# A change to a kernel

A Trainium2 kernel in raw Bass. Each change is traced through the code before it is run; then its result is given, and at the end why.

## The inputs

The reference program's inputs, by name, type and shape:

~~~text
x: float32 [16, 256, 256]
ctx_1024: float32 [16, 256, 256]
mask_1x1xSxS2_ik0: int32 [1, 1, 256, 256]
L0_xattn_Wq: float32 [256, 256]
L0_xattn_bq: float32 [256]
L0_xattn_Wk: float32 [256, 256]
L0_xattn_bk: float32 [256]
L0_xattn_Wv: float32 [256, 256]
L0_xattn_bv: float32 [256]
L0_xattn_Wo: float32 [256, 256]
L0_xattn_bo: float32 [256]
L0_ffn_W_r: float32 [256, 256]
L0_ffn_W_k: float32 [256, 256]
L0_ffn_W_v: float32 [256, 256]
L0_ffn_mu_r: float32 [256]
L0_ffn_mu_k: float32 [256]
L1_xattn_Wq: float32 [256, 256]
L1_xattn_bq: float32 [256]
L1_xattn_Wk: float32 [256, 256]
L1_xattn_bk: float32 [256]
L1_xattn_Wv: float32 [256, 256]
L1_xattn_bv: float32 [256]
L1_xattn_Wo: float32 [256, 256]
L1_xattn_bo: float32 [256]
L1_ffn_router_w: float32 [256, 8]
L1_ffn_router_b: float32 [8]
L1_ffn_W1: float32 [8, 256, 1024]
L1_ffn_b1: float32 [8, 1024]
L1_ffn_W2: float32 [8, 1024, 256]
L1_ffn_b2: float32 [8, 256]
~~~

## The kernel

This version passes the check below. Parts that the changes do not touch are left out, as marked.

~~~python
from contextlib import ExitStack
import numpy as np
import concourse.bass as bass
from concourse import mybir
F32 = mybir.dt.float32
BF16 = mybir.dt.bfloat16
F32R = mybir.dt.float32r
I32 = mybir.dt.int32
U32 = mybir.dt.uint32
ALU = mybir.AluOpType
ACT = mybir.ActivationFunctionType
AX = mybir.AxisListType
P = 128
B, S, D = 16, 256, 256
H = 16
DK = D // H
QT = S // P
NT = B * QT
KC = D // P
HC = P // DK
G = 4
E, FF = 8, 1024
FC = FF // P
R = 2 * P
RT = R // P
SLOT_TILES = (2 * B * S + E * (R - 1)) // R
# ... lines 27 to 33 left out
def keep_rows(dve, kit, tiles, upd, xnew, stats, aggr, x_ready, i):
    n = upd.shape[1]
    dve.tensor_tensor(xnew[:, :, :], kit.x[:, tiles, :], upd[:, :, :], ALU.add).then_inc(x_ready, 1)
    dve.wait_ge(x_ready, 3 * i + 1)
    for t in range(n):
        last = dve.bn_stats(stats[:, t, :], xnew[:, t, :])
    last.then_inc(x_ready, 1)
    dve.wait_ge(x_ready, 3 * i + 2)
    dve.tensor_scalar(kit.x[:, tiles, :], xnew[:, :, :], 1.0, None, ALU.mult)
    for t in range(n):
        last = dve.bn_aggr(aggr[:, t, :], stats[:, t, :])
    last.then_inc(x_ready, 1)
    dve.wait_ge(x_ready, 3 * i + 3)
    dve.tensor_scalar(kit.mv[:, tiles, :], aggr[:, :, :], 1.0, None, ALU.mult)
class Split:
    def __init__(self, nc, ctx, name, parts_d, part_of_pair, zero=None):
        def sb(n, shape, dt=BF16):
            return ctx.enter_context(nc.sbuf_tensor(f"{name}_{n}", shape, dt))
        def sem(n):
            return nc.alloc_semaphore(f"{name}_{n}")
        self.parts_d, self.part_of_pair = parts_d, part_of_pair
        if zero is not None:
            self.zero = zero
            self.whole = sb("whole", [P, KC, S], F32)
# ... lines 58 to 60 left out
        self.rest = sb("rest", [P, KC, S], F32)
        self.parts = sb("parts", [P, 2, 3, KC, S])
        self.stacked = sb("stacked", [PAIRS * DK, 2, H, S])
        self.parting, self.parted = sem("parting"), sem("parted")
        self.written, self.stacks = [sem("written0"), sem("written1")], [sem("stack0"), sem("stack1")]
    def take(self, act, b, ps, bias):
        if not isinstance(b, int) or b > 0:
            act.wait_ge(self.parted, b)
        for c in range(KC):
            last = act.activation(self.whole[:, c, :], ps[:, c, :], ACT.Identity, bias=bias[:, c:c + 1])
        last.then_inc(self.taken, 1)
    def split(self, eng, b, par):
        high, middle, low = (self.parts[:, par, j, :, :] for j in range(3))
        eng.wait_ge(self.taken, b + 1)
        if not isinstance(b, int) or b >= 2:
            eng.wait_ge(self.written[par], (b - par) * 8)
        eng.tensor_tensor(high, self.whole[:, :, :], self.zero[:, 0:1].unsqueeze(2).to_broadcast([P, KC, S]), ALU.add)\
# ... lines 78 to 83 left out
    def free_parts(self, eng, b, par):
        if not isinstance(b, int) or b >= 2:
# ... lines 86 to 98 left out
    def take_middle(self, act, b, par):
        act.wait_ge(self.rested, b + 1)
        act.activation(self.parts[:, par, 1, :, :], self.rest[:, :, :], ACT.Copy).then_inc(self.middles, 1)
# ... lines 102 to 105 left out
    def stack(self, sp, b, par):
# ... lines 107 to 110 left out
        rows = self.parts_d[par].rearrange("j (d h) t -> j d h t", h=H)
        i = 0
        for n in (3, 2, 1):
            j = self.part_of_pair[i]
            src = rows[j:j + 1, :, :, :].to_broadcast([n, DK, H, S]) if self.part_of_pair is K_PART else rows[j:j + n, :, :, :]
# ... lines 116 to 119 left out
def attend_keys(nc, kit, d):
    U = H // 2
    n4 = NT // 4
    PARTS = slice(0, n4), slice(n4, NT)
    with ExitStack() as ctx:
        def sb(name, shape, dt=F32):
            return ctx.enter_context(nc.sbuf_tensor("a_" + name, shape, dt))
        def sem(name):
            return nc.alloc_semaphore("a_" + name)
# ... lines 129 to 131 left out
        all_stats = sb("all_stats", [P, NT, 6])
        added = sb("added", [P, QT, D])
        mask_i = sb("mask_i", [P, QT, S], I32)
        mask_b = sb("mask_b", [P, QT, S], BF16)
        ident_b = sb("ident_b", [P, P], BF16)
        seen = sb("seen", [P, 3, QT])
        rstd = sb("rstd", [P, 2, NT])
        zeros = sb("zeros", [P, D])
        ctxT = sb("ctxT", [P, 2, KC, S])
        centred, xn = sb("centred", [P, QT, D]), sb("xn", [P, QT, D])
        xnT = sb("xnT", [P, KC, S])
# ... lines 143 to 145 left out
        pr = sb("pr", [P, 2, 4, S])
        prT = sb("prT", [P, 2, 2, QT, S])
        oT = sb("oT", [P, 2, H // G, S])
        rden = sb("rden", [P, QT, H])
        on = sb("on", [P, QT, D])
        onT = sb("onT", [P, KC, S])
# ... lines 152 to 154 left out
        ps_step = ctx.enter_context(nc.psum_tensor("a_ps_step", [P, 512], F32))
        ps_o = ctx.enter_context(nc.psum_tensor("a_ps_o", [P, 512], F32))
        ps_s = ctx.enter_context(nc.psum_tensor("a_ps_s", [P, 2, 2, QT, S], F32))
        ps_t = ctx.enter_context(nc.psum_tensor("a_ps_t", [P, 2, QT, S], F32))
        step4 = ps_step[:, :].rearrange("p (a b) -> p a b", a=2)
        w_in, misc_in, ident_in = sem("w_in"), sem("misc_in"), sem("ident_in")
# ... lines 161 to 166 left out
        centred_ready, xn_ready, xnT_ps, xnT_ready = sem("centred_ready"), sem("xn_ready"), sem("xnT_ps"), sem("xnT_ready")
# ... lines 168 to 174 left out
        y_ps, upd_ready, x_ready = sem("y_ps"), sem("upd_ready"), sem("x_ready")
        block = ctx.enter_context(nc.Block())
        def batches(eng, body):
            body(0, 0, True, False)
            with eng.Fori(1, B - 2, 2) as b:
                body(b, 1, False, False)
                body(b + 1, 0, False, False)
            body(B - 1, 1, False, True)
        @block.sync
        def _(sp):
            def load_x(i):
                sp.dma_start(kit.x[:, n4 * i:n4 * (i + 1), :],
                             d["x"][P * n4 * i:P * n4 * (i + 1), :].rearrange("(t p) c -> p t c", p=P)).then_inc(x_in[i], 16)
            load_x(0)
            for buf, w in ((wk, "wkT"), (wq, "wqT"), (wv, "wvT"), (wo, "woT")):
                sp.dma_start(buf[:, :, :], d[w].rearrange("(c p) n -> p c n", p=P)).then_inc(w_in, 16)
            def load(b, par):
                sp.dma_start(ctxT[:, par, :, :], d["ctxT"][:, bass.ds(b * S, S)].rearrange("(c p) n -> p c n", p=P))\
# ... lines 193 to 202 left out
            with sp.Fori(2, B - 1, 2) as b:
# ... lines 204 to 212 left out
        def _(act):
            act.dma_start(kit.ident[:, :], kit.ident_d).then_inc(ident_in, 16)
            act.dma_start(mask_i[:, :, :], d["mask"].rearrange("(t p) k -> p t k", p=P)).then_inc(misc_in, 16)
            for buf, n in ((bq, "bq"), (bk, "bk"), (bv, "bv")):
                act.dma_start(buf[:, :], d[n]).then_inc(misc_in, 16)
            for t in range(QT):
                act.dma_start(added[:, t, :], d["bo"]).then_inc(misc_in, 16)
# ... lines 220 to 223 left out
            act.wait_ge(misc_in, 16 * (4 + QT))
            def step_xnT(b):
                act.wait_ge(xnT_ps, b + 1)
                act.activation(xnT[:, :, :], step4, ACT.Copy).then_inc(xnT_ready, 1)
            def step_k(b):
                act.wait_ge(k_ps, b + 1)
                k.take(act, b, step4, bk)
            def step_q(b):
                act.wait_ge(q_ps, b + 1)
                q.take(act, b, step4, bq)
# ... lines 234 to 246 left out
            def body(b, par, first, last):
                for u in range(U):
# ... lines 249 to 256 left out
                    if u == 6 and not first:
                        act.wait_ge(onT_ps, b)
                        act.activation(onT[:, :, :], step4, ACT.Copy).then_inc(onT_ready, 1)
                    act.wait_ge(t_ps, 2 * (b * U + u) + 2)
                    act.activation(prT[:, u % 2, 1, :, :], ps_t[:, 1, :, :], ACT.Copy).then_inc(prT_act, 1)
            batches(act, body)
            act.wait_ge(onT_ps, B)
            act.activation(onT[:, :, :], step4, ACT.Copy).then_inc(onT_ready, 1)
        @block.gpsimd
        def _(pool):
# ... lines 267 to 269 left out
            def normalize(b):
                if not isinstance(b, int) or b > 0:
                    pool.wait_ge(xnT_ps, b)
                rows = bass.ds(QT * b, QT)
                pool.tensor_tensor(centred[:, :, :], kit.x[:, rows, :], kit.mv[:, rows, 0:1].to_broadcast([P, QT, D]),
                                   ALU.subtract).then_inc(centred_ready, 1)
                pool.wait_ge(centred_ready, b + 1)
                pool.tensor_tensor(xn[:, :, :], centred[:, :, :],
                                   rstd[:, 0, rows].unsqueeze(2).to_broadcast([P, QT, D]), ALU.mult).then_inc(xn_ready, 1)
# ... lines 279 to 286 left out
            with pool.Fori(2, B - 1, 2) as b:
# ... lines 288 to 292 left out
        def _(dve):
            def statistics(i):
                tiles = range(NT)[PARTS[i]]
                for t in tiles:
                    if t % n4 == 0:
                        dve.wait_ge(x_in[t // n4], 16)
# ... lines 299 to 307 left out
            dve.tensor_copy(ident_b[:, :], kit.ident[:, :]).then_inc(setup, 1)
            dve.wait_ge(sd_ready, 1)
            dve.reciprocal(rstd[:, 0, PARTS[0]], rstd[:, 1, PARTS[0]]).then_inc(setup, 1)
            dve.wait_ge(misc_in, 16 * (4 + QT))
# ... lines 312 to 330 left out
            def maxima(b, u, par):
                n = b * U + u
                if not isinstance(b, int) or n >= 2:
                    dve.wait_ge(pr_ready, 2 * (n - 1))
                for i in range(2):
                    rows = slice(QT * i, QT * (i + 1))
                    dve.wait_ge(s_ps, 2 * n + i + 1)
                    dve.tensor_reduce(mx[:, par, rows], ps_s[:, par, i, :, :], AX.X, ALU.max).then_inc(mx_ready, 1)
                    dve.wait_ge(mx_ready, 2 * n + i + 1)
                    dve.tensor_scalar(nmx[:, par, rows], mx[:, par, rows], -SCALE, None, ALU.mult).then_inc(nmx_ready, 1)
# ... lines 341 to 360 left out
            def body(b, par, first, last):
                for u in range(U):
# ... lines 363 to 377 left out
                    if u == 7 and not first:
                        keep_rows(dve, kit, bass.ds(QT * (b - 1), QT), upd, xnew, stats, aggr, x_ready, b - 1)
            def take_group(group, par):
                dve.tensor_copy(oT[:, par, group, :], ps_o[:, 0:S]).then_inc(oT_ready, 1)
            batches(dve, body)
            dve.wait_ge(o_ps, B * H // G)
            take_group(H // G - 1, 1)
            step_back(B - 1, 0)
            step_back(B - 1, 1)
            step_y(B - 1)
            keep_rows(dve, kit, bass.ds(QT * (B - 1), QT), upd, xnew, stats, aggr, x_ready, B - 1)
        @block.tensor
        def _(pe):
            pe.wait_ge(ident_in, 16)
            pe.wait_ge(w_in, 64)
# ... lines 393 to 396 left out
            def step_xnT(b):
                pe.wait_ge(xn_ready, b + 1)
                for c in range(KC):
                    for t in range(QT):
                        last = pe.transpose(step4[:, c, P * t:P * (t + 1)], xn[:, t, P * c:P * (c + 1)], kit.ident[:, :])
# ... lines 402 to 409 left out
            def step_q(b):
                pe.wait_ge(xnT_ready, b + 1)
                for m in range(KC):
                    last = product(step4[:, m, :], lambda c: wq[:, c, P * m:P * (m + 1)], lambda c: xnT[:, c, :], KC)
# ... lines 414 to 419 left out
            def step_back(b, par, half, bank_free):
                pe.wait_ge(*bank_free)
                pe.wait_ge(oT_ready, b * (H // G) + 2 * half + 2)
                for t in range(QT):
                    for i in range(2):
                        last = pe.transpose(ps_step[:, (2 * t + i) * P:(2 * t + i + 1) * P],
                                            oT[:, par, 2 * half + i, P * t:P * (t + 1)], kit.ident[:, :])
                last.then_inc(back_ps, 1)
            def step_onT(b, bank_free):
                pe.wait_ge(*bank_free)
                pe.wait_ge(on_ready, 2 * b + 2)
                for c in range(KC):
                    for t in range(QT):
                        last = pe.transpose(step4[:, c, P * t:P * (t + 1)], on[:, t, P * c:P * (c + 1)], kit.ident[:, :])
# ... lines 434 to 448 left out
            def turn(b, u, i):
                n = b * U + u
                pe.wait_ge(pr_ready, 2 * n + i + 1)
                if not isinstance(b, int) or n >= 1:
                    pe.wait_ge((prT_dve, prT_act)[i], n)
                for k in range(QT):
                    for t in range(QT):
                        last = pe.transpose(ps_t[:, i, k, P * t:P * (t + 1)],
                                            pr[:, u % 2, 2 * i + t, P * k:P * (k + 1)], kit.ident[:, :])
                last.then_inc(t_ps, 1)
            def values(b, u, par):
# ... lines 460 to 462 left out
                if u % 2 == 0 and (not isinstance(b, int) or n >= 2):
# ... lines 464 to 466 left out
                for k in range(QT):
                    for i in range(2):
                        h = 2 * u + i
                        j = 2 * DK * (h % G)
                        last = pe.matmul(ps_o[j:j + 2 * DK, 0:S], va[:, par, k, h, :], prT[:, u % 2, i, k, :],
# ... lines 472 to 484 left out
            def body(b, par, first, last):
                for u in range(U):
# ... lines 487 to 505 left out
                    for i in range(2):
                        turn(b, u, i)
# ... lines 508 to 518 left out
            values(B - 1, U - 1, 1)
            step_back(B - 1, 1, 0, (upd_ready, B))
            step_back(B - 1, 1, 1, (on_ready, 2 * B - 1))
            step_onT(B - 1, (on_ready, 2 * B))
            step_y(B - 1)
def channel_mix(nc, kit, d):
    with ExitStack() as ctx:
        def sb(name, shape, dt=F32):
            return ctx.enter_context(nc.sbuf_tensor("b_" + name, shape, dt))
        def sem(name):
            return nc.alloc_semaphore("b_" + name)
        def psum(name):
            return ctx.enter_context(nc.psum_tensor("b_" + name, [P, 2, S], F32))
        wr, wk, wv = (sb(n, [P, KC, D]) for n in ("wr", "wk", "wv"))
        mu, rest = sb("mu", [P, 2, KC]), sb("rest", [P, 2, KC])
        rstd = sb("rstd", [P, 2, NT])
        xn = sb("xn", [P, QT, D])
        xT = sb("xT", [P, KC, S + 1])
        part = sb("part", [P, 2, KC, S])
        mix = sb("mix", [P, 2, 2, KC, S])
        kk = sb("kk", [P, KC, S])
# ... lines 540 to 544 left out
        ps_x, ps_r, ps_k, ps_y = (psum(n) for n in ("ps_x", "ps_r", "ps_k", "ps_y"))
        w_in, mu_in = sem("w_in"), sem("mu_in")
        setup, sd_ready = sem("setup"), sem("sd_ready")
        xn_ready, x_ps, xT_ready, part_ready = sem("xn_ready"), sem("x_ps"), sem("xT_ready"), sem("part_ready")
        mixed = sem("mixed")
        k_ps, kk_ready, r_ps, gate_ready = sem("k_ps"), sem("kk_ready"), sem("r_ps"), sem("gate_ready")
        y_ps, upd_ready, x_ready = sem("y_ps"), sem("upd_ready"), sem("x_ready")
        block = ctx.enter_context(nc.Block())
        def batches(eng, body):
            body(0, 0, False)
            with eng.Fori(1, B - 2, 2) as b:
                body(b, 1, False)
                body(b + 1, 0, False)
            body(B - 1, 1, True)
        @block.sync
        def _(sp):
            for i, n in enumerate(("mu_r", "mu_k")):
                sp.dma_start(mu[:, i, :], d[n]).then_inc(mu_in, 16)
            for buf, w in ((wk, "wkT"), (wr, "wrT"), (wv, "wvT")):
                sp.dma_start(buf[:, :, :], d[w].rearrange("(c p) n -> p c n", p=P)).then_inc(w_in, 16)
# ... lines 565 to 572 left out
        def _(act):
# ... lines 574 to 576 left out
            def turned(b):
                act.wait_ge(x_ps, b + 1)
                if not isinstance(b, int) or b > 0:
                    act.wait_ge(mixed, b)
                act.activation(xT[:, :, 1:S + 1], ps_x[:, :, :], ACT.Copy).then_inc(xT_ready, 1)
                for i in range(2):
                    for c in range(KC):
                        last = act.activation(part[:, i, c, :], ps_x[:, c, :], ACT.Copy, scale=mu[:, i, c:c + 1])
                last.then_inc(part_ready, 1)
            def gates(b):
                act.wait_ge(r_ps, b + 1)
                if not isinstance(b, int) or b > 0:
# ... lines 589 to 597 left out
        def _(dve):
# ... lines 599 to 605 left out
            def normalize(b):
                if not isinstance(b, int) or b > 0:
                    dve.wait_ge(x_ps, b)
                for t in range(QT):
                    last = dve.tensor_scalar(xn[:, t, :], kit.x[:, QT * b + t, :], kit.mv[:, QT * b + t, 0:1],
                                             rstd[:, 0, bass.ds(QT * b + t, 1)], ALU.subtract, ALU.mult)
                last.then_inc(xn_ready, 1)
            def mixing(b, par):
                dve.wait_ge(xT_ready, b + 1)
                dve.wait_ge(part_ready, b + 1)
                for i in range(2):
                    for c in range(KC):
                        last = dve.scalar_tensor_tensor(out=mix[:, par, i, c, :], in0=xT[:, c, 0:S],
# ... lines 619 to 623 left out
            def body(b, par, last):
# ... lines 625 to 636 left out
                keep_rows(dve, kit, bass.ds(QT * b, QT), upd, xnew, stats, aggr, x_ready, b)
            batches(dve, body)
        @block.tensor
        def _(pe):
            pe.wait_ge(w_in, 48)
            def turn(b):
                pe.wait_ge(xn_ready, b + 1)
                if not isinstance(b, int) or b > 0:
                    pe.wait_ge(part_ready, b)
                for c in range(KC):
                    for t in range(QT):
                        last = pe.transpose(ps_x[:, c, P * t:P * (t + 1)], xn[:, t, P * c:P * (c + 1)], kit.ident[:, :])
                last.then_inc(x_ps, 1)
            turn(0)
            def body(b, par, last):
# ... lines 652 to 657 left out
                if not isinstance(b, int) or b > 0:
                    pe.wait_ge(gate_ready, b)
                for t in range(QT):
                    for c in range(KC):
                        mm = pe.matmul(ps_r[:, t, :], mix[:, par, 0, c, P * t:P * (t + 1)], wr[:, c, :],
                                       start=c == 0, stop=c == KC - 1)
                mm.then_inc(r_ps, 1)
                if not last:
                    turn(b + 1)
                pe.wait_ge(kk_ready, 2 * b + 2)
                if not isinstance(b, int) or b > 0:
# ... lines 669 to 675 left out
def attend_heads(nc, kit, d):
# ... lines 677 to 679 left out
    HV = 12
    W = G * P
    with ExitStack() as ctx:
        def sb(name, shape, dt=F32):
            return ctx.enter_context(nc.sbuf_tensor("c_" + name, shape, dt))
        def sem(name):
            return nc.alloc_semaphore("c_" + name)
        wq, wk, wv = (sb(n, [P, KC, D]) for n in ("wq", "wk", "wv"))
        wo = sb("wo", [P, H // G, D])
        bq, bk = sb("bq", [P, KC]), sb("bk", [P, KC])
        bv, bo = sb("bv", [P, D]), sb("bo", [P, D])
        minus_i = sb("minus_i", [P, P], BF16)
        rstd = sb("rstd", [P, 2, NT])
        shift_mean = sb("shift_mean", [P, 2, NT])
        ctxT = sb("ctxT", [P, 2, KC, S])
        xn = sb("xn", [P, QT, D])
        xnT = sb("xnT", [P, KC, S])
        q, k = Split(nc, ctx, "c_q", kit.q_parts_d, Q_PART), Split(nc, ctx, "c_k", kit.k_parts_d, K_PART)
        va = sb("va", [P, 2, QT, H, 2 * DK])
        mx = sb("mx", [P, 2, P])
        mxb = sb("mxb", [P, P], BF16)
        pr = sb("pr", [P, U, H, P])
        tree = sb("tree", [P, HALF, P])
        den, rden = sb("den", [P, 2, P]), sb("rden", [P, 2, P])
        oT = sb("oT", [P, H // G, P])
        upd, xnew = sb("upd", [P, 1, D]), sb("xnew", [P, 1, D])
        stats, aggr = sb("stats", [P, 1, 6]), sb("aggr", [P, 1, 2])
        ps_a = ctx.enter_context(nc.psum_tensor("c_ps_a", [P, 2, S], F32))
# ... lines 708 to 714 stand in the diff
        k_ps, q_ps, v_ps, v_ready = sem("k_ps"), sem("q_ps"), sem("v_ps"), sem("v_ready")
        s_ps, halves_ready, max_ready, shifted = sem("s_ps"), sem("halves_ready"), sem("max_ready"), sem("shifted")
        e_ready, tree_ready, den_ready, rden_ready = sem("e_ready"), sem("tree_ready"), sem("den_ready"), sem("rden_ready")
        pr_dve, pr_pool, pv_done = sem("pr_dve"), sem("pr_pool"), sem("pv_done")
        oT_ready, y_ps, upd_ready, x_ready = sem("oT_ready"), sem("y_ps"), sem("upd_ready"), sem("x_ready")
        block = ctx.enter_context(nc.Block())
        def batches(eng, body):
            body(0, 0, True, False)
            with eng.Fori(1, B - 2, 2) as b:
                body(b, 1, False, False)
                body(b + 1, 0, False, False)
            body(B - 1, 1, False, True)
        @block.sync
        def _(sp):
            for buf, w in ((wk, "wkT"), (wq, "wqT"), (wv, "wvT"), (wo, "woT")):
                sp.dma_start(buf[:, :, :], d[w].rearrange("(c p) n -> p c n", p=P)).then_inc(w_in, 16)
# ... lines 731 to 736 stand in the diff
                k.stack(sp, b, b)
                q.stack(sp, b, b)
            with sp.Fori(2, B - 1, 2) as b:
                for i in range(2):
                    sp.wait_ge(v_ready, b + i - 1)
# ... lines 742 to 747 stand in the diff
                act.dma_start(buf[:, :], d[n]).then_inc(misc_in, 16)
            act.wait_ge(setup, 1)
            act.activation(rstd[:, 1, :], rstd[:, 0, :], ACT.Sqrt).then_inc(sd_ready, 1)
            act.wait_ge(misc_in, 16 * 4)
            act.wait_ge(upd_ready, 1)
            def step_xnT(b):
                act.wait_ge(xnT_ps, b + 1)
                act.activation(xnT[:, :, :], ps_b[:, :, :], ACT.Copy).then_inc(xnT_ready, 1)
            def normalize(b):
                for t in range(QT):
                    tile = bass.ds(QT * b + t, 1)
                    last = act.activation(xn[:, t, :], kit.x[:, tile, :].rearrange("p t c -> p (t c)"), ACT.Identity,
                                          bias=shift_mean[:, 1, tile], scale=rstd[:, 0, tile])
                last.then_inc(xn_ready, 1)
            def numerators(b, i):
                n = b * U + i
                if not isinstance(b, int) or b > 0:
                    act.wait_ge(pv_done, n - U + 1)
                act.wait_ge(shifted, n + 1)
                for half in range(2):
                    hs = slice(HALF * half, HALF * (half + 1))
                    act.activation(pr[:, i, hs, :], ps_s[:, hs, :], ACT.Exp, scale=SCALE).then_inc(e_ready, 1)
            def take_o(j):
                act.wait_ge(pv_done, 2 * j + 2)
                if not isinstance(j, int) or j > 0:
                    act.wait_ge(y_ps, j)
                act.activation(oT[:, :, :], ps_o[:, :, :], ACT.Copy).then_inc(oT_ready, 1)
            normalize(0)
# ... lines 776 to 797 left out
            take_o(2 * B - 1)
        @block.gpsimd
        def _(pool):
            pool.memset(va[:, :, :, :, :], 0.0).then_inc(zeros_ready, 1)
            def add_heads(n, i, early):
                if not isinstance(n, int) or n > 0:
# ... lines 804 to 810 left out
                if not early:
# ... lines 812 to 825 left out
            probabilities(B * U - 1, U - 1)
        @block.vector
        def _(dve):
            dve.tensor_scalar(rstd[:, 0, :], kit.mv[:, :, 1], EPS, None, ALU.add).then_inc(setup, 1)
            dve.tensor_scalar(minus_i[:, :], kit.ident[:, :], -1.0, None, ALU.mult).then_inc(setup, 1)
            dve.wait_ge(misc_in, 16 * 4)
# ... lines 832 to 852 left out
            def denominators(n, i, early):
                dve.wait_ge(den_ready, n + 1)
                if not early:
# ... lines 856 to 865 left out
            def keep(j):
                dve.wait_ge(upd_ready, j + 2)
                keep_rows(dve, kit, bass.ds(j, 1), upd, xnew, stats, aggr, x_ready, j)
# ... lines 869 to 893 left out
            probabilities(B * U - 2, U - 2)
            denominators(B * U - 1, U - 1, False)
            probabilities(B * U - 1, U - 1)
            for j in (2 * B - 2, 2 * B - 1):
# ... lines 898 to 900 left out
        def _(pe):
            pe.wait_ge(setup, 2)
            pe.wait_ge(w_in, 64)
# ... lines 904 to 907 left out
            def step_xnT(b):
                pe.wait_ge(xn_ready, b + 1)
                for c in range(KC):
                    for t in range(QT):
                        last = pe.transpose(ps_b[:, c, P * t:P * (t + 1)], xn[:, t, P * c:P * (c + 1)], kit.ident[:, :])
# ... lines 913 to 918 left out
            def step_q(b):
                pe.wait_ge(xnT_ready, b + 1)
                for m in range(KC):
                    last = product(ps_b[:, m, :], lambda c: wq[:, c, P * m:P * (m + 1)], lambda c: xnT[:, c, :], KC)
# ... lines 923 to 930 left out
            def scores(b, i, par):
# ... lines 932 to 936 left out
                for h in range(H):
                    if h % HALF == 0 and (not isinstance(b, int) or n > 0):
# ... lines 939 to 952 left out
            def values(b, i, par):
# ... lines 954 to 957 left out
                if k == 0 and (not isinstance(b, int) or n > 0):
# ... lines 959 to 996 left out
                        step_y(2 * b - 2)
                    if i == 2 and not first:
                        pe.wait_ge(upd_ready, 2 * b)
                        step_y(2 * b - 1)
                    if i == 3 and not last:
                        pe.wait_ge(q.rested, b + 2)
                        step_v(b + 1, 1 - par)
            batches(pe, body)
            values(B - 1, 2, 1)
            values(B - 1, 3, 1)
            pe.wait_ge(upd_ready, 2 * B - 1)
            step_y(2 * B - 2)
            pe.wait_ge(upd_ready, 2 * B)
            step_y(2 * B - 1)
def route(nc, kit, d):
    PAIR = 2
    NJ = NT // PAIR
    with ExitStack() as ctx:
        def sb(name, shape, dt=F32):
            return ctx.enter_context(nc.sbuf_tensor("r_" + name, shape, dt))
        def sem(name):
            return ctx.enter_context(nc.semaphore("r_" + name))
        wr, br = sb("wr", [P, KC, E]), sb("br", [P, E])
        order = sb("order", [P, E])
        tile_no = sb("tile_no", [P, SLOT_TILES])
        before = sb("before", [P, P])
        before_b, ones_b = sb("before_b", [P, P], BF16), sb("ones_b", [P, P], BF16)
# ... lines 1024 to 1030 stand in the diff
        first_at = sb("first_at", [P, NT])
        one_hot = sb("one_hot", [P, 2, NT, E])
        taken = sb("taken", [P, NT, E], BF16)
        ex = sb("ex", [P, NT])
        rank, total, upto = sb("rank", [P, NT, E]), sb("total", [P, NT, E]), sb("upto", [P, NT, E])
        tiles_i, tiles_f = sb("tiles_i", [P, E], I32), sb("tiles_f", [P, E])
        upto_e, start_e = sb("upto_e", [P, E]), sb("start_e", [P, E])
# ... lines 1038 to 1048 stand in the diff
        pick = sem("pick")
# ... lines 1050 to 1069 stand in the diff
            for buf, n in ((br, "br"), (order, "order"), (tile_no, "tile_no"), (before, "before")):
                act.dma_start(buf[:, :], d[n]).then_inc(misc_in, 16)
# ... lines 1072 to 1080 stand in the diff
        def _(dve):
            dve.tensor_scalar(rstd[:, 0, :], kit.mv[:, :, 1], EPS, None, ALU.add).then_inc(setup, 1)
            dve.wait_ge(misc_in, 16 * 5)
            dve.tensor_copy(before_b[:, :], before[:, :]).then_inc(setup, 1)
            dve.memset(ones_b[:, :], 1.0).then_inc(setup, 1)
            dve.memset(ones[:, :], 1.0).then_inc(setup, 1)
            dve.wait_ge(sd_ready, 1)
            dve.reciprocal(rstd[:, 0, :], rstd[:, 1, :]).then_inc(setup, 1)
            dve.wait_ge(setup, 5)
            def rows(j, par):
                for t in range(PAIR):
                    last = dve.tensor_scalar(xn[:, par, t, :], kit.x[:, PAIR * j + t, :], kit.mv[:, PAIR * j + t, 0:1],
                                             rstd[:, 0, bass.ds(PAIR * j + t, 1)], ALU.subtract, ALU.mult)
# ... lines 1094 to 1116 stand in the diff
            order_b = order[:, :].unsqueeze(1).to_broadcast(every)
            def spread(v):
                return v.unsqueeze(2).to_broadcast(every)
            for i in range(2):
                of = low if i else lg
                dve.tensor_reduce(top[:, i, :], of[:, :, :], AX.X, ALU.max).then_inc(pick, 1)
                dve.wait_ge(pick, 4 * i + 1)
                dve.tensor_tensor(hit[:, :, :], of[:, :, :], spread(top[:, i, :]), ALU.is_equal).then_inc(pick, 1)
                dve.wait_ge(pick, 4 * i + 2)
                dve.tensor_tensor(hit[:, :, :], hit[:, :, :], order_b, ALU.mult).then_inc(pick, 1)
                dve.wait_ge(pick, 4 * i + 3)
                dve.tensor_reduce(first_at[:, :], hit[:, :, :], AX.X, ALU.min).then_inc(place, 1)
                dve.wait_ge(place, 3 * i + 1)
                dve.tensor_tensor(one_hot[:, i, :, :], order_b, spread(first_at[:, :]), ALU.is_equal).then_inc(place, 1)
                dve.wait_ge(place, 3 * i + 2)
                if i == 0:
                    dve.tensor_scalar(low[:, :, :], one_hot[:, 0, :, :], -3e38, None, ALU.mult).then_inc(place, 1)
                    dve.wait_ge(place, 3)
                    dve.tensor_tensor(low[:, :, :], low[:, :, :], lg[:, :, :], ALU.add).then_inc(pick, 1)
                    dve.wait_ge(pick, 4)
                else:
                    dve.tensor_tensor(taken[:, :, :], one_hot[:, 0, :, :], one_hot[:, 1, :, :], ALU.add).then_inc(taken_ready, 1)
                    dve.tensor_tensor(first_at[:, :], top[:, 1, :], top[:, 0, :], ALU.subtract).then_inc(pick, 1)
            dve.wait_ge(ex_ready, 1)
            dve.tensor_scalar(top[:, 0, :], ex[:, :], 1.0, None, ALU.add).then_inc(pick, 1)
            dve.wait_ge(pick, 9)
            dve.reciprocal(kit.gate[:, 0, :], top[:, 0, :]).then_inc(pick, 1)
            dve.wait_ge(pick, 10)
            dve.tensor_tensor(kit.gate[:, 1, :], kit.gate[:, 0, :], ex[:, :], ALU.mult).then_inc(pick, 1)
            dve.wait_ge(counts_ps, 1)
            dve.tensor_copy(rank[:, :, :], ps_r[:, :].rearrange("p (t e) -> p t e", e=E)).then_inc(place, 1)
            dve.tensor_copy(total[:, :, :], ps_n[:, :].rearrange("p (t e) -> p t e", e=E)).then_inc(place, 1)
            dve.wait_ge(place, 7)
            for e in range(E):
# ... lines 1151 to 1154 left out
            dve.tensor_scalar(tiles_i[:, :], upto[:, NT - 1, :], float(R - 1), None, ALU.add).then_inc(place, 1)
# ... lines 1156 to 1161 left out
            dve.tensor_tensor_scan(upto_e[:, :], ones[:, 0:E], tiles_f[:, :], 0.0, ALU.mult, ALU.add).then_inc(place, 1)
# ... lines 1163 to 1165 left out
            dve.tensor_scalar(start_e[:, :], start_e[:, :], float(R), None, ALU.mult).then_inc(place, 1)
            dve.wait_ge(place, 16)
            dve.tensor_tensor(rank[:, :, :], rank[:, :, :], start_e[:, :].unsqueeze(1).to_broadcast(every), ALU.add)\
                .then_inc(place, 1)
            dve.wait_ge(place, 17)
            for i in range(2):
                dve.tensor_tensor(hit[:, :, :], one_hot[:, i, :, :], rank[:, :, :], ALU.mult).then_inc(place, 1)
                dve.wait_ge(place, 18 + 3 * i)
                dve.tensor_reduce(slot_f[:, :], hit[:, :, :], AX.X, ALU.add).then_inc(place, 1)
                dve.wait_ge(place, 19 + 3 * i)
                dve.tensor_copy(kit.slot[:, i, :], slot_f[:, :]).then_inc(place, 1)
                dve.wait_ge(place, 20 + 3 * i)
            whole = [P, SLOT_TILES, E]
            dve.tensor_tensor(past[:, :, :], tile_no[:, :].unsqueeze(2).to_broadcast(whole),
                              upto_e[:, :].unsqueeze(1).to_broadcast(whole), ALU.is_ge).then_inc(place, 1)
            dve.wait_ge(place, 24)
            dve.tensor_reduce(past_n[:, :], past[:, :, :], AX.X, ALU.add).then_inc(place, 1)
            dve.wait_ge(place, 25)
            dve.tensor_scalar(kit.expert[:, :], past_n[:, :], float(E - 1), None, ALU.min).then_inc(place, 1)
            dve.wait_ge(place, 26)
        @block.gpsimd
        def _(pool):
            pool.wait_ge(place, 23)
            for i in range(2):
                for t in range(NT):
                    pool.indirect_dma_start(out=kit.sorted_d, out_offset=bass.IndirectOffsetOnAxis(ap=kit.slot[:, i, t:t + 1], axis=0),
                                            in_=kit.x[:, t, :], in_offset=None).then_inc(moved, 16)
            pool.wait_ge(moved, 16 * 2 * NT)
# ... lines 1194 to 1223 stand in the diff
            pe.matmul(ps_r[:, :], before_b[:, :], flat, start=True, stop=True)
            pe.matmul(ps_n[:, :], ones_b[:, :], flat, start=True, stop=True).then_inc(counts_ps, 1)
def experts(nc, kit, d):
    T = SLOT_TILES
    PAIRS_F = FC // 2
    TERMS = ((0, 0), (1, 0), (0, 1))
    with ExitStack() as ctx:
        def sb(name, shape, dt=F32):
            return ctx.enter_context(nc.sbuf_tensor("e_" + name, shape, dt))
        def sem(name):
            return ctx.enter_context(nc.semaphore("e_" + name))
        w1 = [sb(f"w1_{n}", [P, KC, FF], F32R) for n in ("high", "low")]
        w2 = [sb(f"w2_{n}", [P, FC, D], F32R) for n in ("high", "low")]
        rows = sb("rows", [P, RT, D])
        rowsT = [sb(f"rowsT{i}", [P, KC, R], F32R) for i in range(2)]
        b1 = sb("b1_now", [P, FC])
        h = sb("h", [P, 2, 2, R])
        hT = [sb(f"hT{i}", [P, 2, 2, R], F32R) for i in range(2)]
        y = sb("y", [P, RT, D])
        ps_x = ctx.enter_context(nc.psum_tensor("e_ps_x", [P, KC, R], F32))
        ps_h = ctx.enter_context(nc.psum_tensor("e_ps_h", [P, FC, R], F32))
        ps_y = ctx.enter_context(nc.psum_tensor("e_ps_y", [P, RT, D], F32))
        rows_in, y_out = sem("rows_in"), sem("y_out")
        x_ps, xT_high, xT_ready = sem("x_ps"), sem("xT_high"), sem("xT_ready")
        w1_high, w1_ready, w2_high, w2_ready = sem("w1_high"), sem("w1_ready"), sem("w2_high"), sem("w2_ready")
        b1_ready = sem("b1_ready")
        h_ps, h_whole, h_high, h_ready = sem("h_ps"), sem("h_whole"), sem("h_high"), sem("h_ready")
        y_ps, y_ready = sem("y_ps"), sem("y_ready")
        block = ctx.enter_context(nc.Block())
        def expert_of(eng, j):
            return eng.value_load(kit.expert[0:1, bass.ds(j, 1)], min_val=0, max_val=E - 1)
        def tiles(eng, body):
            body(0, True, False)
            with eng.Fori(1, T - 1) as j:
# ... lines 1258 to 1264 left out
        def _(sp):
            def load(j):
                sp.dma_start(rows[:, :, :], kit.sorted_d[bass.ds(j * R, R), :].rearrange("(t p) c -> p t c", p=P))\
                    .then_inc(rows_in, 16)
            load(0)
            def body(j, first, last):
                if not last:
                    sp.wait_ge(x_ps, j + 1)
                    load(j + 1)
                sp.wait_ge(y_ready, j + 1)
                sp.dma_start(kit.outs_d[bass.ds(j * R, R), :].rearrange("(t p) c -> p t c", p=P), y[:, :, :])\
# ... lines 1276 to 1279 left out
        def _(act):
            def rows_high(j):
                act.wait_ge(x_ps, j + 1)
                act.activation(rowsT[0][:, :, :], ps_x[:, :, :], ACT.Copy).then_inc(xT_high, 1)
# ... lines 1284 to 1294 left out
            def high(j, p, first):
# ... lines 1296 to 1299 left out
                act.activation(hT[0][:, p % 2, :, :], h[:, p % 2, :, :], ACT.Copy).then_inc(h_high, 1)
# ... lines 1301 to 1309 left out
        def _(pool):
# ... lines 1311 to 1314 left out
            with pool.Fori(0, T) as j:
# ... lines 1316 to 1319 left out
        def _(dve):
# ... lines 1321 to 1334 left out
            def rows_low(j):
                dve.wait_ge(xT_high, j + 1)
                dve.tensor_tensor(rowsT[1][:, :, :], ps_x[:, :, :], rowsT[0][:, :, :].bitcast(F32), ALU.subtract)\
# ... lines 1338 to 1344 left out
            def finish(j, first):
# ... lines 1346 to 1349 left out
                dve.tensor_tensor(y[:, :, :], ps_y[:, :, :], kit.b2[:, bass.ds(e, 1), :].to_broadcast([P, RT, D]),
# ... lines 1351 to 1389 left out
        def _(pe):
            def turn_rows(j):
                pe.wait_ge(rows_in, 16 * (j + 1))
                for c in range(KC):
                    for t in range(RT):
                        last = pe.transpose(ps_x[:, c, P * t:P * (t + 1)], rows[:, t, P * c:P * (c + 1)], kit.ident[:, :])
                last.then_inc(x_ps, 1)
# ... lines 1397 to 1432 left out
def combine(nc, kit, out):
    N = 4
    with ExitStack() as ctx:
        x = ctx.enter_context(nc.sbuf_tensor("f_x", [P, NT, D], F32, side="right"))
# ... lines 1437 to 1441 left out
        n4 = NT // 4
        @block.sync
        def _(sp):
            for i in range(4):
                sp.dma_start(x[:, n4 * i:n4 * (i + 1), :],
                             kit.x_d[P * n4 * i:P * n4 * (i + 1), :].rearrange("(t p) c -> p t c", p=P)).then_inc(x_in[i], 16)
            for i in range(8):
                sp.wait_ge(x_in[4 * i // n4], 16)
# ... lines 1450 to 1454 left out
        def _(pool):
            for t in range(NT):
# ... lines 1457 to 1459 left out
                for i in range(2):
                    pool.indirect_dma_start(out=y[:, t % N, i, :], out_offset=None, in_=kit.outs_d,
                                            in_offset=bass.IndirectOffsetOnAxis(ap=kit.slot[:, i, t:t + 1], axis=0))\
                        .then_inc(y_in[t % N], 16)
        @block.vector
        def _(dve):
            for t in range(NT):
                if t % n4 == 0:
                    dve.wait_ge(x_in[t // n4], 16)
# ... lines 1469 to 1474 left out
def network(nc, d, out):
    with ExitStack() as ctx:
        kit = Kit()
        x_rows = ctx.enter_context(ExitStack())
        kit.x = x_rows.enter_context(nc.sbuf_tensor("x_rows", [P, NT, D], F32, side="right"))
        kit.mv = ctx.enter_context(nc.sbuf_tensor("mean_var", [P, NT, 2], F32))
        kit.ident = ctx.enter_context(nc.sbuf_tensor("identity", [P, P], F32))
        kit.ident_d = d["ident"]
        kit.sorted_d = nc.dram_tensor("sorted_rows", [SLOT_TILES * R, D], F32, kind="Internal").ap()
        kit.outs_d = nc.dram_tensor("expert_rows", [SLOT_TILES * R, D], F32, kind="Internal").ap()
        kit.q_parts_d = nc.dram_tensor("q_parts", [2, 3, D, S], BF16, kind="Internal").ap()
        kit.k_parts_d = nc.dram_tensor("k_parts", [2, 3, D, S], BF16, kind="Internal").ap()
        kit.x_d = nc.dram_tensor("x_waiting", [NT * P, D], F32, kind="Internal").ap()
# ... lines 1488 to 1493 left out
        with ExitStack() as moe:
            kit.w1 = moe.enter_context(nc.sbuf_tensor("w1", [P, E, KC, FF], F32))
            kit.w2 = moe.enter_context(nc.sbuf_tensor("w2", [P, E, FC, D], F32))
            kit.b1 = moe.enter_context(nc.sbuf_tensor("b1", [P, E, FC], F32))
            kit.b2 = moe.enter_context(nc.sbuf_tensor("b2", [P, E, D], F32))
            kit.gate = moe.enter_context(nc.sbuf_tensor("gate", [P, 2, NT], F32))
            kit.slot = moe.enter_context(nc.sbuf_tensor("slot", [P, 2, NT], U32))
            kit.expert = moe.enter_context(nc.sbuf_tensor("expert", [P, SLOT_TILES], I32))
            kit.w_in = moe.enter_context(nc.semaphore("w_in"))
# ... lines 1503 to 1506 left out
def kernel(**inputs):
# ... lines 1508 to 1517 left out
    a = {"x": z["x"].reshape(B * S, D), "ctxT": turned(z["ctx_1024"].reshape(B * S, D)),
         "mask": z["mask_1x1xSxS2_ik0"].reshape(S, S), "ident": np.eye(P, dtype=np.float32)}
# ... lines 1520 to 1535 left out
    a["D_b1"] = np.ascontiguousarray(z["L1_ffn_b1"].reshape(E, FC, P).transpose(2, 0, 1))
    a["D_b2"] = to_all(z["L1_ffn_b2"])
    a["D_wr"], a["D_br"] = z["L1_ffn_router_w"], to_all(z["L1_ffn_router_b"])
    a["D_order"] = to_all(np.arange(-E, 0, dtype=np.float32))
# ... lines 1540 to 1543 left out
    out = nc.dram_tensor("out", [B * S, D], F32, kind="ExternalOutput").ap()
    network(nc, d, out)
    r = run_bass_kernel_spmd(nc, [{"in_" + k: v for k, v in a.items()}], core_ids=[0])
    return r.results[0]["out"].reshape(B, S, D)
~~~

## The check

Each version is built for the chip and then run in the instruction-level simulator with its race detector on. The run must end, and the outputs must be finite and agree with the reference within bounds. A version can fail by a data race, a semaphore race, a deadlock, NaN or inf, wrong values, a read of memory that it has not written, or a refusal by the build. The simulator fills memory that was never written with NaN and refuses most reads of bytes that still belong to an earlier tile.

## Change 1, to the kernel above

~~~diff
--- before.py
+++ after.py
@@ -708,7 +708,7 @@
         ps_b = ctx.enter_context(nc.psum_tensor("c_ps_b", [P, 2, S], F32))
         ps_o = ctx.enter_context(nc.psum_tensor("c_ps_o", [P, H // G, P], F32))
         ps_s = ctx.enter_context(nc.psum_tensor("c_ps_s", [P, H, P], F32))
-        w_in, misc_in = sem("w_in"), sem("misc_in")
+        w_in, misc_in, x_saved = sem("w_in"), sem("misc_in"), sem("x_saved")
         ctx_in = [sem("ctx_in0"), sem("ctx_in1")]
         setup, sd_ready, zeros_ready = sem("setup"), sem("sd_ready"), sem("zeros_ready")
         xn_ready, xnT_ps, xnT_ready = sem("xn_ready"), sem("xnT_ps"), sem("xnT_ready")
@@ -731,6 +731,10 @@
             def load(b, par):
                 sp.dma_start(ctxT[:, par, :, :], d["ctxT"][:, bass.ds(b * S, S)].rearrange("(c p) n -> p c n", p=P))\
                     .then_inc(ctx_in[par], 16)
+            def save_x(b):
+                sp.wait_ge(x_ready, 3 * QT * (b + 1))
+                sp.dma_start(kit.x_d[bass.ds(b * S, S), :].rearrange("(t p) c -> p t c", p=P),
+                             kit.x[:, bass.ds(QT * b, QT), :]).then_inc(x_saved, 16)
             load(0, 0)
             load(1, 1)
             for b in range(2):
@@ -742,6 +746,10 @@
                     load(b + i, i)
                     k.stack(sp, b + i, i)
                     q.stack(sp, b + i, i)
+                    save_x(b + i - 2)
+            save_x(B - 2)
+            save_x(B - 1)
+            sp.wait_ge(x_saved, 16 * B)
         @block.scalar
         def _(act):
             for buf, n in ((bq, "bq"), (bk, "bk"), (bv, "bv"), (bo, "bo")):
@@ -1024,7 +1032,7 @@
         ones = sb("ones", [P, NT])
         rstd = sb("rstd", [P, 2, NT])
         xn = sb("xn", [P, 2, PAIR, D])
-        xnT = sb("xnT", [P, KC, PAIR * P])
+        xnT = sb("xnT", [P, 2, KC, PAIR * P])
         lg = sb("lg", [P, NT, E])
         low, hit = sb("low", [P, NT, E]), sb("hit", [P, NT, E])
         top = sb("top", [P, 2, NT])
@@ -1038,11 +1046,11 @@
         slot_f = sb("slot_f", [P, NT])
         past = sb("past", [P, SLOT_TILES, E])
         past_n = sb("past_n", [P, SLOT_TILES])
-        ps_x = ctx.enter_context(nc.psum_tensor("r_ps_x", [P, KC, PAIR * P], F32))
-        ps_l = ctx.enter_context(nc.psum_tensor("r_ps_l", [P, PAIR, E], F32))
+        ps_x = ctx.enter_context(nc.psum_tensor("r_ps_x", [P, 2, KC, PAIR * P], F32))
+        ps_l = ctx.enter_context(nc.psum_tensor("r_ps_l", [P, 2, PAIR, E], F32))
         ps_r = ctx.enter_context(nc.psum_tensor("r_ps_r", [P, NT * E], F32))
         ps_n = ctx.enter_context(nc.psum_tensor("r_ps_n", [P, NT * E], F32))
-        misc_in, x_saved = sem("misc_in"), [sem(f"x_saved{i}") for i in range(4)]
+        misc_in = sem("misc_in")
         setup, sd_ready = sem("setup"), sem("sd_ready")
         xn_ready, xn_kept, x_ps, xnT_ready = sem("xn_ready"), sem("xn_kept"), sem("x_ps"), sem("xnT_ready")
         l_ps, lg_ready = sem("l_ps"), sem("lg_ready")
@@ -1050,20 +1058,14 @@
         ex_ready, taken_ready, counts_ps, place = sem("ex_ready"), sem("taken_ready"), sem("counts_ps"), sem("place")
         moved = sem("moved")
         block = ctx.enter_context(nc.Block())
-        n4 = NT // 4
         @block.sync
         def _(sp):
-            for i in range(4):
-                sp.dma_start(kit.x_d[P * n4 * i:P * n4 * (i + 1), :].rearrange("(t p) c -> p t c", p=P),
-                             kit.x[:, n4 * i:n4 * (i + 1), :]).then_inc(x_saved[i], 16)
             for e in range(E):
                 sp.dma_start(kit.w1[:, e, :, :], d["w1"][e].rearrange("(c p) f -> p c f", p=P)).then_inc(kit.w_in, 16)
                 sp.dma_start(kit.w2[:, e, :, :], d["w2"][e].rearrange("(f p) n -> p f n", p=P)).then_inc(kit.w_in, 16)
             for buf, n in ((kit.b1, "b1"), (kit.b2, "b2")):
                 sp.dma_start(buf[:, :, :], d[n]).then_inc(kit.w_in, 16)
             sp.wait_ge(kit.w_in, 16 * (2 * E + 2))
-            for i in range(4):
-                sp.wait_ge(x_saved[i], 16)
         @block.scalar
         def _(act):
             act.dma_start(wr[:, :, :], d["wr"].rearrange("(c p) e -> p c e", p=P)).then_inc(misc_in, 16)
@@ -1072,9 +1074,16 @@
             act.wait_ge(setup, 1)
             act.activation(rstd[:, 1, :], rstd[:, 0, :], ACT.Sqrt).then_inc(sd_ready, 1)
             act.wait_ge(misc_in, 16 * 5)
-            with act.Fori(0, NJ) as j:
+            def take(j, par, early):
                 act.wait_ge(x_ps, j + 1)
-                act.activation(xnT[:, :, :], ps_x[:, :, :], ACT.Copy).then_inc(xnT_ready, 1)
+                if not early:
+                    act.wait_ge(l_ps, j - 1)
+                act.activation(xnT[:, par, :, :], ps_x[:, par, :, :], ACT.Copy).then_inc(xnT_ready, 1)
+            take(0, 0, True)
+            take(1, 1, True)
+            with act.Fori(2, NJ - 1, 2) as j:
+                take(j, 0, False)
+                take(j + 1, 1, False)
             act.wait_ge(pick, 8)
             act.activation(ex[:, :], first_at[:, :], ACT.Exp).then_inc(ex_ready, 1)
         @block.vector
@@ -1094,23 +1103,19 @@
                 last.then_inc(xn_ready, 1)
                 dve.wait_ge(xn_ready, j + 1)
                 dve.tensor_scalar(kit.x[:, bass.ds(PAIR * j, PAIR), :], xn[:, par, :, :], 1.0, None, ALU.mult).then_inc(xn_kept, 1)
-            for i in range(4):
-                dve.wait_ge(x_saved[i], 16)
             rows(0, 0)
-            def logits(j):
+            def logits(j, par):
                 dve.wait_ge(l_ps, j + 1)
-                dve.tensor_tensor(lg[:, bass.ds(PAIR * j, PAIR), :], ps_l[:, :, :],
+                dve.tensor_tensor(lg[:, bass.ds(PAIR * j, PAIR), :], ps_l[:, par, :, :],
                                   br[:, :].unsqueeze(1).to_broadcast([P, PAIR, E]), ALU.add).then_inc(lg_ready, 1)
             rows(1, 1)
-            logits(0)
             with dve.Fori(2, NJ - 1, 2) as j:
-                dve.wait_ge(x_ps, j - 1)
-                rows(j, 0)
-                logits(j - 1)
-                dve.wait_ge(x_ps, j)
-                rows(j + 1, 1)
-                logits(j)
-            logits(NJ - 1)
+                for i in range(2):
+                    dve.wait_ge(x_ps, j + i - 1)
+                    rows(j + i, i)
+                    logits(j + i - 2, i)
+            logits(NJ - 2, 0)
+            logits(NJ - 1, 1)
             dve.wait_ge(lg_ready, NJ)
             dve.wait_ge(xn_kept, NJ)
             every = [P, NT, E]
@@ -1194,30 +1199,37 @@
         @block.tensor
         def _(pe):
             pe.wait_ge(misc_in, 16 * 5)
-            def turn(j, par):
+            def turn(j, par, early):
                 pe.wait_ge(xn_ready, j + 1)
+                if not early:
+                    pe.wait_ge(xnT_ready, j - 1)
                 for c in range(KC):
                     for t in range(PAIR):
-                        last = pe.transpose(ps_x[:, c, P * t:P * (t + 1)], xn[:, par, t, P * c:P * (c + 1)], kit.ident[:, :])
+                        last = pe.transpose(ps_x[:, par, c, P * t:P * (t + 1)], xn[:, par, t, P * c:P * (c + 1)],
+                                            kit.ident[:, :])
                 last.then_inc(x_ps, 1)
-            def logits(j):
+            def logits(j, par, early):
                 pe.wait_ge(xnT_ready, j + 1)
-                if not isinstance(j, int) or j > 0:
-                    pe.wait_ge(lg_ready, j)
+                if not early:
+                    pe.wait_ge(lg_ready, j - 1)
                 for t in range(PAIR):
                     for c in range(KC):
-                        last = pe.matmul(ps_l[:, t, :], xnT[:, c, P * t:P * (t + 1)], wr[:, c, :],
+                        last = pe.matmul(ps_l[:, par, t, :], xnT[:, par, c, P * t:P * (t + 1)], wr[:, c, :],
                                          start=c == 0, stop=c == KC - 1)
                 last.then_inc(l_ps, 1)
-            turn(0, 0)
-            logits(0)
-            with pe.Fori(1, NJ - 2, 2) as j:
-                turn(j, 1)
-                logits(j)
-                turn(j + 1, 0)
-                logits(j + 1)
-            turn(NJ - 1, 1)
-            logits(NJ - 1)
+            turn(0, 0, True)
+            turn(1, 1, True)
+            logits(0, 0, True)
+            turn(2, 0, False)
+            logits(1, 1, True)
+            with pe.Fori(3, NJ - 2, 2) as j:
+                turn(j, 1, False)
+                logits(j - 1, 0, False)
+                turn(j + 1, 0, False)
+                logits(j, 1, False)
+            turn(NJ - 1, 1, False)
+            logits(NJ - 2, 0, False)
+            logits(NJ - 1, 1, False)
             pe.wait_ge(taken_ready, 1)
             pe.wait_ge(setup, 3)
             flat = taken[:, :, :].rearrange("p t e -> p (t e)")
~~~

### Trace

1. Hunks in order.
- attend_heads: new semaphore `x_saved`; `save_x(b)` on SP stores `kit.x` tiles 2b, 2b+1 to `kit.x_d` after `x_ready >= 6(b+1)`; final wait `x_saved >= 256`.
- route: `xnT` becomes [P,2,KC,256]; `ps_x` [P,2,2,256]; `ps_l` [P,2,2,8].
- route: the four saves and their SP and DVE waits on `x_saved[i]` are removed.
- route ACT: `take(j, par, early)` with a new wait on `l_ps`.
- route DVE: `logits(j, par)` lags `rows` by two pairs.
- route PE: `turn` and `logits` take `par`; waits on `xnT_ready >= j-1` and `lg_ready >= j-1`; `turn` runs one pair ahead.

2. Threshold of `save_x`. In attend_heads `keep(j)` calls `keep_rows(..., bass.ds(j, 1), ..., x_ready, j)`, three increments per tile. Batch b holds tiles 2b and 2b+1. The wait is 3·2·(b+1) = 6b+6, the third increment of tile i = 2b+1 (3i+3 = 6b+6). For b=0 it is 6, for b=7 48, for b=15 96 = 3·NT. The counts agree.

3. Does that increment cover the write of `kit.x`? In `keep_rows`:
- `dve.tensor_scalar(kit.x[:, tiles, :], xnew[:, :, :], 1.0, None, ALU.mult)` carries no increment;
- the next DVE instruction is `bn_aggr` (n = 1), with `last.then_inc(x_ready, 1)`.
The Trainium skill, "PSUM — Partial Sum Buffer", states that the VectorE queue is strict FIFO and that an engine-attached update fires when its instruction completes. The Trainium skill, "VectorE: DVE Perf Modes", warns that the drain is no visibility fence: the op directly behind a writer can read its tail stale, and a semaphore or one intervening op removes that. Here the reader is a DMA, issued after a semaphore raised by the completion of the later `bn_aggr`. The write is one instruction ahead of the increment in the same FIFO. The order rests on that increment covering the earlier instruction; it is indirect and stays as a residual risk.

4. Can the new SP wait hang? Loop b = 2, 4, …, 14, i = 0, 1 gives `save_x(0..13)`, then 14 and 15: 16 DMAs, 16·16 = 256 = `16 * B`. `save_x(n-2)` follows the stacks of batch n and delays the load and stacks of batch n+1. It needs tile 2(n-2)+1 kept. PE runs `step_y(2 * b - 1)` at `i == 2` of batch b; with b = n-1 this is tile 2n-3, the needed one. It precedes `step_v(b + 1, ...)` at `i == 3`, and depends on the stacks of batch n-1, already issued. For n=2: tile 1 comes from PE batch 1, i=2, and SP has issued loads 0..2 and stacks 0..2. Whether PE or DVE need load n+1 before that point lies in lines left out (832–996); the printed `q.rested >= b + 2` and `step_v(b + 1)` reach only one batch ahead. The last two saves wait on 90 and 96, which the tail `for j in (2 * B - 2, 2 * B - 1)` serves. No cycle appears.

5. `x_saved` is shared by DMAs in flight, but its only wait is the full 256, which no partial set of increments meets.

6. Removed waits. DVE in route waited on `x_saved[i]` before `rows` overwrites `kit.x`. The saves now end inside attend_heads, where SP holds until `x_saved >= 256`; route is a later block. Within attend_heads each tile is written once by `keep(j)`, before its save; ACT `normalize` only reads. `kit.x_d` rows b·256..b·256+255 for b = 0..15 cover all 4096 rows that `combine` reads, with layout `(t p)` matching tiles 2b, 2b+1.

7. PSUM layout of route. `ps_x` is 2·2·256·4 = 4096 bytes per partition: par 0 at bytes 0–2047, par 1 at 2048–4095, a bank each if the tensor starts on a bank. `ps_l` is 2·2·8·4 = 128 bytes: par 0 at bytes 0–63, par 1 at bytes 64–127. Both halves lie in one 2 KiB bank, on all 128 partitions. `ps_r` and `ps_n` are 1024 bytes each. At most five banks of eight are used.

8. `ps_x` and `xnT`. NJ = 16.
- `turn(j)` writes `ps_x[par]` after `xnT_ready >= j-1`, the completion of `take(j-2)`, the last reader of that half. For j=2: 1; j=8: 7; j=15: 14.
- `take(j)` writes `xnT[par]` after `l_ps >= j-1`, the end of PE `logits(j-2)`, its last reader.
- `rows(j)` rewrites `xn[par]` after `x_ps >= j-1`, the end of `turn(j-2)`.
- PE loop j = 3, 5, …, 13: turns 3..14, logits 2..13; tail gives turn 15, logits 14, 15. Parities match the index. ACT loop covers 2..15; DVE `logits` covers 0..13, then 14, 15.
These pairs are ordered, and ACT reading one `ps_x` bank while PE writes the other involves different banks.

9. SBUF growth in route is 2048 bytes of `xnT` per partition. No total is formed.

10. `ps_l`, bank level. Is PE's write of one half ordered against DVE's read of the other?
- PE `logits(1, 1, True)` waits only on `xnT_ready >= 2`; `early` skips the `lg_ready` wait. It writes bytes 64–127.
- DVE `logits(0, 0)` waits on `x_ps >= 1`, `rows(2)`, then `l_ps >= 1`, and reads bytes 0–63.
- The PE side: its preceding `turn(2)` waits `xn_ready >= 3`, raised inside `rows(2)`, before DVE's read. So PE does not know the read has finished. DVE's read needs only `l_ps >= 1`, so it does not follow PE's `logits(1)` either.
- Middle trip: PE `logits(8)` waits `lg_ready >= 7`, which is DVE `logits(6)`; DVE `logits(7)` reads par 1 after `l_ps >= 8` and is free to overlap. The preceding `turn(9)` needs `rows(9)`, which DVE issues just before `logits(7)`, so both start together.
- Last: PE `logits(15)` waits `lg_ready >= 14`; DVE `logits(14)` is unordered with it.
The removed wait `pe.wait_ge(lg_ready, j)` had kept PE out of this bank until the previous read ended. The Trainium skill, "PSUM — Partial Sum Buffer", states that two engines on one bank and quadrant collide even at disjoint columns, and that PSUM is to be guarded by bank rather than by address. A TensorE write and a VectorE read share the `ps_l` bank with no order, from j=1 onward.

11. Values in `ps_l`. `start=c == 0` clears the bank's written-bits, not data; each group (t, c = 0..1) finishes before the next starts, and the other half is only read afterwards. The sums would be right apart from the collision.

12. Deadlock in route. `turn(2)` needs `rows(2)` (after `x_ps >= 1`) and `take(0)`; `take(2)` needs `l_ps >= 1`; PE `logits(2)` needs DVE `logits(0)`, `turn(3)` needs `rows(3)`, behind `logits(0)`, which needs `l_ps >= 1`, already issued. Every wait points backward.

13. Weighing. The build has no illegal operand: DMA touches only SBUF and DRAM, PSUM fits. The indirect order of step 3 comes earlier in the run and would also show as a data race, but the later increment on the same FIFO probably closes it. The unordered pair of step 10 exists on every schedule, first at PE `logits(1, 1, True)` against DVE `logits(0, 0)`. The doubt is whether detection works by bank or by byte, since the bytes are disjoint. The forecast is a data race, a PSUM bank conflict on `ps_l`.

Verdict before the run: it fails with a data race (chance of passing: 14 in 100).

### Result

The version failed with a data race.

~~~text
PsumBankConflict: PSUM bank conflict (core 0): DVE READ(r_ps_l) and the earlier PE WRITE(r_ps_l) both use PSUM bank 2, partitions 0-31, and nothing orders them: the earlier instruction is PE instruction #5780 and engine DVE is only synchronized with PE instructions through #5772.
Prior Instruction I-5923 :  PE Matmult out=[dt.float32@r_ps_l_set+24:[[32, 128], [1, 8]]] in=[dt.float32@r_wr_set+8:[[16, 128], [1, 8]], dt.float32@r_xnT_set+896:[[1024, 128], [1, 128]]] start_tensor_calc=False stop_tensor_calc=True tile_size=(128, 128) tile_position=(0, 0)  update:S[r_l_ps]++1
Current Instruction I-5548 : DVE TensorTensor out=[dt.float32@r_lg_set:R[DVE_tmp_5557][[256, 128], [1, 16]]] in=[dt.float32@r_ps_l_set:[[32, 128], [1, 16]], dt.float32@r_br_set:[[8, 128], [0, 2], [1, 8]]] op=AluOpType.add  update:S[r_lg_ready]++1
~~~

## Trying a fix

Step 10 found this. The PE write at `r_ps_l_set+24` is the `t` 1 part of `par` 1, and the DVE read starts at offset 0, `par` 0; both lie in bank 2. The `ps_l` declaration must give each parity its own bank, which keeps the lag.

~~~diff
--- before.py
+++ after.py
@@ -1048,5 +1048,5 @@
         past_n = sb("past_n", [P, SLOT_TILES])
         ps_x = ctx.enter_context(nc.psum_tensor("r_ps_x", [P, 2, KC, PAIR * P], F32))
-        ps_l = ctx.enter_context(nc.psum_tensor("r_ps_l", [P, 2, PAIR, E], F32))
+        ps_l = ctx.enter_context(nc.psum_tensor("r_ps_l", [P, 2, PAIR, S], F32))
         ps_r = ctx.enter_context(nc.psum_tensor("r_ps_r", [P, NT * E], F32))
         ps_n = ctx.enter_context(nc.psum_tensor("r_ps_n", [P, NT * E], F32))
@@ -1107,5 +1107,5 @@
             def logits(j, par):
                 dve.wait_ge(l_ps, j + 1)
-                dve.tensor_tensor(lg[:, bass.ds(PAIR * j, PAIR), :], ps_l[:, par, :, :],
+                dve.tensor_tensor(lg[:, bass.ds(PAIR * j, PAIR), :], ps_l[:, par, :, 0:E],
                                   br[:, :].unsqueeze(1).to_broadcast([P, PAIR, E]), ALU.add).then_inc(lg_ready, 1)
             rows(1, 1)
@@ -1215,5 +1215,5 @@
                 for t in range(PAIR):
                     for c in range(KC):
-                        last = pe.matmul(ps_l[:, par, t, :], xnT[:, par, c, P * t:P * (t + 1)], wr[:, c, :],
+                        last = pe.matmul(ps_l[:, par, t, 0:E], xnT[:, par, c, P * t:P * (t + 1)], wr[:, c, :],
                                          start=c == 0, stop=c == KC - 1)
                 last.then_inc(l_ps, 1)
~~~

Each parity of `ps_l` now spans 2·256·4 = 2048 bytes, so with its start on bank 2 the halves take banks 2 and 3. Reuse of one half stays ordered by `lg_ready >= j - 1` and `l_ps >= j + 1`. PSUM use is at most six banks of eight. The matmul and the read still cover `E` columns. The remaining risks are a start off a bank boundary and a later fault that the first one hid; both look small. Chance of passing: 90 in 100.

The patched version passed the check.

The run confirms that with 2048 bytes per parity the bank conflict is gone and no second fault shows in the simulator; the patched version was not run on a chip. It cures the fault: the lag of two pairs, the double buffers and the early saves stay, with no wait added. It gives up only PSUM space, one more bank for `ps_l`. No other printed place needs mending: each half of `ps_x` already fills a bank.

## Why change 1 failed

The rule that decides the case comes from the message and from the PSUM page cited in step 10: two engines on one bank and quadrant collide even at disjoint columns. In the original kernel `pe.wait_ge(lg_ready, j)` held PE until the previous read ended. A chip would be harmed: that page reports a collision error and mostly wrong data for the reader when the accesses overlap (not run).

The trace in hindsight. Step 10 decided it, on the bank arithmetic of step 7, whose count of at most five banks holds. One sentence of step 4 is false: the count 90 is the third increment of tile 29 (3·29 + 3), whose `step_y` PE runs at `i == 2` of batch 15, so of the two counts only 96 belongs to the tail tiles 30 and 31; this did not affect the outcome. The message settles step 13's doubt: disjoint bytes in one bank are still reported. The patched version leaves `save_x` and `keep_rows` untouched and passed, so step 3's indirect order is accepted by the simulator; that settles nothing about the chip. Step 4 rested partly on left-out lines, step 6 on unseen ordering between blocks.

To carry over. When a raw Bass change double-buffers a PSUM tensor by a parity index and loosens the waits to match, compute the bytes per half: halves that do not each fill whole 2 KiB banks can share one, and then accesses by two different engines to that bank in the same 32-partition quadrant must still be ordered, reads against reads included.
